# A change to a kernel

A Trainium2 kernel in raw Bass. Each change is traced through the code before it is run; then its result is given, and at the end why.

## The inputs

The reference program's inputs, by name, type and shape:

~~~text
L0_attn_a_x: float32 [4, 512, 128]
L0_attn_a_W1: float32 [128, 256]
L0_attn_a_b1: float32 [256]
L0_attn_a_W2: float32 [128, 256]
L0_attn_a_b2: float32 [256]
L0_attn_a_conv_w: float32 [256, 4]
L0_attn_a_conv_b: float32 [256]
L0_attn_a_A_log: float32 [256, 16]
L0_attn_a_x_proj_w: float32 [256, 96]
L0_attn_a_dt_proj_w: float32 [64, 256]
L0_attn_a_dt_proj_b: float32 [256]
L0_attn_a_D_skip: float32 [256]
L0_attn_a_Wo: float32 [256, 128]
L0_attn_a_bo: float32 [128]
L0_attn_b_Wqkv: float32 [384, 128]
L0_attn_b_bqkv: float32 [384]
L0_attn_b_Wd: float32 [128, 128]
L0_attn_b_bd: float32 [128]
L0_ffn_ln1_g: float32 [128]
L0_ffn_ln1_b: float32 [128]
L0_ffn_ln2_g: float32 [128]
L0_ffn_ln2_b: float32 [128]
L0_ffn_wq: float32 [128, 128]
L0_ffn_bq: float32 [128]
L0_ffn_wk: float32 [128, 128]
L0_ffn_bk: float32 [128]
L0_ffn_wv: float32 [128, 128]
L0_ffn_bv: float32 [128]
L0_ffn_wo: float32 [128, 128]
L0_ffn_bo: float32 [128]
L0_ffn_gate_w: float32 [128, 8]
L0_ffn_gate_b: float32 [8]
L0_ffn_w1: float32 [8, 128, 512]
L0_ffn_b1: float32 [8, 512]
L0_ffn_w2: float32 [8, 512, 128]
L0_ffn_b2: float32 [8, 128]
~~~

## The kernel

This version passes the check below. Parts that the changes do not touch are left out, as marked.

~~~python
from contextlib import ExitStack, contextmanager
import numpy as np
import concourse.bass as bass
import concourse.mybir as mybir
F32 = mybir.dt.float32
BF16 = mybir.dt.bfloat16
ALU = mybir.AluOpType
ACT = mybir.ActivationFunctionType
AX = mybir.AxisListType
P = 128
B, S, H = 4, 512, 128
T = B * S
# ... lines 13 to 15 left out
MLP, N_STATE, DT_RANK, CONV_K = 256, 16, 64, 4
HALVES = MLP // P
NH, HD = 16, 8
E, F = 8, 512
FT = F // P
SCALE = float(HD) ** -0.5
# ... lines 22 to 32 left out
def lay_out(inputs):
# ... lines 34 to 42 left out
    def padded_heads(m):
        wide = np.zeros((GROUPS, GROUP, HEAD_COLS, H), np.float32)
        wide[:, :, :HD] = m.reshape(GROUPS, GROUP, HD, H)
        return wide.reshape(GROUPS, P, H).transpose(1, 0, 2)
    def rotary(fn, other):
        angle = np.tile(np.arange(S, dtype=np.float32), (P, 1))
        return np.where((np.arange(P) % HD < 2)[:, None], fn(angle), np.float32(other)).astype(np.float32)
# ... lines 50 to 56 left out
    rows = {"m_bo": a("bo"), "f_bv": f("bv"), "f_bo": f("bo"), "gate_b": f("gate_b"),
            "d_bv": d("bqkv")[2 * H:], "d_bd": d("bd")}
    arrays = {
        "in_L0_attn_a_x": g["L0_attn_a_x"],
        "vec": np.concatenate([cols[n] for n in VEC], axis=1),
        "rows": np.broadcast_to(np.concatenate([rows[n] for n in ROW])[None, :], (P, NROW)),
# ... lines 63 to 67 left out
        "f_w1": f("w1").transpose(1, 0, 2), "f_w2": f("w2").reshape(E, FT, P, H).transpose(2, 0, 1, 3),
        "f_b2": f("b2"), "countdown": np.tile(E - np.arange(E, dtype=np.float32), (P, 1)),
        "d_wqkv": d("Wqkv").T, "d_wd": padded_heads(d("Wd").T),
        "cos": rotary(np.cos, 1.0), "sin": rotary(np.sin, 0.0) * np.where(np.arange(P) % HD == 0, -1, 1)[:, None].astype(np.float32),
        "head_sum": np.kron(np.eye(NH), np.ones((HD, 1))).astype(np.float32),
        "off_blocks": 1 - np.kron(np.eye(P // 16), np.ones((16, 16))).astype(np.float32),
        "ident_b": np.eye(P).astype(bf16), "mask_up": (np.triu(np.ones((P, P)), 1) * -1e30).astype(bf16),
        "mask_diag4": np.tile(np.triu(np.ones((P, P)), 0) * -1e30, (1, TPB)).astype(bf16),
        "ones_f": np.ones((P, HEAD_COLS), np.float32), "ones": np.ones((PARTS, NH * S), bf16),
# ... lines 77 to 82 left out
def vec(core, name, k=0, n=1):
    c = VEC[name][0] + k
    return core.vec[:, c:c + n]
def row(core, name):
    c, n = ROW[name]
    return core.rows[:, c:c + n]
def load_phase(core, nc):
    loaded = core.sem("x_and_weights_loaded")
    with nc.Block() as block:
        @block.sync
        def _(sp):
            n = 0
            x_tiles = core.dram["in_L0_attn_a_x"].rearrange("b (n p) h -> p (b n) h", p=P)
            for dst, src in [(core.x[:, :, :], x_tiles)] + [(core.w[k], core.dram[k]) for k in core.w]:
                sp.dma_start(dst, src).then_inc(loaded, 16)
                n += 16
            sp.wait_ge(loaded, n)
# ... lines 100 to 102 left out
def mamba_phase(core, nc):
    sem, x_sb = core.sem, core.x
    with ExitStack() as ctx:
        def sb(name, shape, dt=F32):
            return ctx.enter_context(nc.sbuf_tensor("m_" + name, shape, dt))
        ps = ctx.enter_context(nc.psum_tensor("m_ps", [P, 8, 512], F32))
        XT, U_IN, G_IN, XP, DT = 0, 1, 3, 5, 6
# ... lines 110 to 124 left out
        part = sb("part", [32, S], BF16)
        rest = sb("rest", [32, 2, S])
# ... lines 127 to 139 left out
        names = ("passed pad_zeroed a_exp a_ready ln_stats ln_mv ln_var ln_rstd ln_done xT_ps xT_sb proj_ps u_in gate_out "
                 "conv_step conv_out u_out xp_ps dt_sb split dt_ps z_out z_abs e_out one_e_out den_out rden_out "
                 "log_out quot_out log1p_out delta_out du_out b_ps b_sb decay_out drive_out c_ps scan_out hC_out "
                 "y_ps yD_out yg_out o_ps o_added x_out")
        s = {n: sem("m_" + n) for n in names.split()}
        W1, W2, Wx, Wdt, Wo = (core.w[n] for n in ("m_W1", "m_W2", "m_xp", "m_dt", "m_Wo"))
        FREE = {"b_sb": 1, "decay": 2, "drive": 2, "hC_out": 1, "y_ps": 2, "x_out": 1}
        with nc.Block() as block:
            @block.gpsimd
            def _(pool):
# ... lines 150 to 153 left out
                pool.sem_inc(s["drive_out"], FREE["drive"])
                with pool.Fori(0, B) as b:
                    now = bass.ds(b * S, S)
                    pool.wait_ge(s["du_out"], b + 1)
                    for n in range(N_STATE):
# ... lines 159 to 161 left out
                        pool.sem_inc(s["passed"], 1)
                        nc.gpsimd.tensor_tensor(drive[:, n % 2, :, :], du[:, :, now],
                                                b_row[:, n % 2, :].unsqueeze(1).to_broadcast([P, HALVES, S]),
                                                ALU.mult).then_inc(s["drive_out"], 1)
            @block.scalar
            def _(act):
# ... lines 168 to 170 left out
                with act.Fori(0, B) as b:
# ... lines 172 to 182 left out
                    act.sem_inc(s["passed"], 1)
# ... lines 184 to 190 left out
                act.sem_inc(s["b_sb"], FREE["b_sb"])
                with act.Fori(0, B) as b:
                    now = bass.ds(b * S, S)
                    act.wait_ge(s["delta_out"], b + 1)
                    for n in range(N_STATE):
# ... lines 196 to 200 left out
                        act.sem_inc(s["passed"], 1)
# ... lines 202 to 206 left out
            def _(dve):
# ... lines 208 to 210 left out
                with dve.Fori(0, B) as b:
# ... lines 212 to 215 left out
                    dve.sem_inc(s["passed"], 1)
# ... lines 217 to 222 left out
                    for t in range(TPB):
                        last = nc.vector.tensor_scalar(xn[:, t, :], x_sb[:, b * TPB + t, :], mv[:, t, 0:1],
                                                       rstd[:, t:t + 1], ALU.subtract, ALU.mult)
# ... lines 226 to 238 left out
                with dve.Fori(0, B) as b:
# ... lines 240 to 242 left out
                    src = ps[DT_RANK:DT_RANK + 2 * N_STATE, XP, :]
                    nc.vector.tensor_copy(part[:, :], src).then_inc(s["split"], 1)
                    dve.wait_ge(s["split"], 6 * b + 1)
                    nc.vector.tensor_copy(bc[0:32, now], part[:, :])
                    nc.vector.tensor_tensor(rest[:, 0, :], src, part[:, :], ALU.subtract).then_inc(s["split"], 1)
                    dve.wait_ge(s["split"], 6 * b + 2)
                    nc.vector.tensor_copy(part[:, :], rest[:, 0, :]).then_inc(s["split"], 1)
                    dve.wait_ge(s["split"], 6 * b + 3)
                    nc.vector.tensor_copy(bc[32:64, now], part[:, :]).then_inc(s["split"], 1)
                    nc.vector.tensor_tensor(rest[:, 1, :], rest[:, 0, :], part[:, :],
                                            ALU.subtract).then_inc(s["split"], 1)
                    dve.wait_ge(s["split"], 6 * b + 5)
                    nc.vector.tensor_copy(bc[64:96, now], rest[:, 1, :]).then_inc(s["split"], 1)
# ... lines 256 to 287 left out
                dve.sem_inc(s["scan_out"], FREE["decay"])
                dve.sem_inc(s["hC_out"], FREE["hC_out"])
                dve.sem_inc(s["x_out"], FREE["x_out"])
                with dve.Fori(0, B) as b:
                    now = bass.ds(b * S, S)
                    tiles = bass.ds(b * TPB, TPB)
                    for n in range(N_STATE):
# ... lines 295 to 305 left out
                        nc.vector.tensor_tensor(hC[:, n % 2, :, :], h[:, n % 2, :, :],
                                                ps[:, C_BANK, :].unsqueeze(1).to_broadcast([P, HALVES, S]),
# ... lines 308 to 321 left out
                    nc.vector.tensor_tensor(x_sb[:, tiles, :], x_sb[:, tiles, :],
                                            row(core, "m_bo").unsqueeze(1).to_broadcast([P, TPB, H]),
                                            ALU.add).then_inc(s["x_out"], 1)
            @block.tensor
            def _(pe):
# ... lines 327 to 338 left out
                with pe.Fori(0, B) as b:
# ... lines 340 to 350 left out
                    pe.wait_ge(s["split"], 6 * b + 6)
                    pe.wait_ge(s["z_out"], b + 1)
                pe.sem_inc(s["y_ps"], FREE["y_ps"])
                with pe.Fori(0, B) as b:
                    now = bass.ds(b * S, S)
                    def spread(bank, r):
                        return nc.tensor.matmul(ps[:, bank, :], core.pick[:, r:r + 1].to_broadcast([96, P]),
# ... lines 358 to 382 left out
def layer_norm_stats(nc, dve, pool_rstd, src, tiles, buf, s, pre, i):
    for t in range(tiles):
        last = nc.vector.bn_stats(buf["stats"][:, t, :], src(t))
    last.then_inc(s[pre + "_stats"], 1)
    dve.wait_ge(s[pre + "_stats"], i)
    dve.sem_inc(s["passed"], 1)
    for t in range(tiles):
        last = nc.vector.bn_aggr(buf["mv"][:, t, :], buf["stats"][:, t, :])
# ... lines 391 to 394 left out
    for t in range(tiles):
        last = nc.vector.tensor_scalar(buf["out"][:, t, :], src(t), buf["mv"][:, t, 0:1], buf["rstd"][:, t:t + 1],
                                       ALU.subtract, ALU.mult)
# ... lines 398 to 401 left out
                            ALU.pow).then_inc(s[pre + "_rstd"], 1)
LN_NAMES = ("stats", "mv", "var", "rstd", "done")
PARTS = 3
QK_ROWS = PARTS * PARTS * HD
SHIFT_ROWS = QK_ROWS + PARTS
# ... lines 407 to 412 stand in the diff
        def sb(name, shape, dt=F32):
            return ctx.enter_context(nc.sbuf_tensor(tag + name, shape, dt))
        ps = ctx.enter_context(nc.psum_tensor(tag + "ps", [P, 8, 512], F32))
        UP, MAXQ, SCORE, O_BANK, MISC, MOE2 = (0, 1), (2, 3), (0, 2), 4, 5, (6, 7)
        ln = {}
        for n in ("ln0", "ln1", "ln2"):
            ln[n] = {"stats": sb(n + "stats", [P, TPB, 6]), "mv": sb(n + "mv", [P, TPB, 2]),
                     "var_eps": sb(n + "var", [P, TPB]), "rstd": sb(n + "rstd", [P, TPB]),
                     "out": sb(n + "out", [P, TPB, H])}
        hnT = sb("hnT", [P, S])
# ... lines 423 to 430 stand in the diff
        max_rest = sb("max_rest", [NH * TPB, 2, P])
        e_sb = sb("e", [P, 2, GROUP, S])
        o_raw = sb("o_raw", [P, S])
        z_inv = sb("z_inv", [P, TPB, GROUP])
        o_nat = sb("o_nat", [P, TPB, NH, HD])
# ... lines 436 to 439 left out
        top = sb("top", [P, TPB])
        first = sb("first", [P, TPB])
        onehot = sb("onehot", [P, TPB, E])
        onehotT = sb("onehotT", [E, S])
        mid = sb("mid", [P, 2, FT, S])
# ... lines 445 to 451 stand in the diff
        s = {n: core.sem(tag + n) for n in names.split()}
        s.update({n + m: core.sem(tag + n + m) for n in ("ln_", "ln2_") for m in LN_NAMES})
        w = core.w
        q_scr, k_scr, m_scr = core.q_scr, core.k_scr, core.m_scr
        HEADS_Q = NH * TPB
        STEPS = GROUPS * TPB
        PAIRS = GROUP // 2
        AHEAD_AT = 8
        LAST_WITH = 5
        WITH_EXPERT = [range(e * HEADS_Q // (LAST_WITH + 1), (e + 1) * HEADS_Q // (LAST_WITH + 1))
                       if e <= LAST_WITH else () for e in range(E)]
# ... lines 463 to 484 stand in the diff
            def _(sp):
# ... lines 486 to 512 stand in the diff
                    shifts(b)
            @block.scalar
            def _(act):
                act.sem_inc(s["e_out"], 2)
                act.sem_inc(s["o_raw_out"], 1)
                def biased(b):
                    act.wait_ge(s["qk_ps"], b + 1)
                    for i, n in enumerate(("bq", "bk")):
                        nc.scalar.activation(qk[:, i, :], ps[:, MOE2[i], :], ACT.Identity,
                                             bias=vec(core, n)).then_inc(s["qk_sb"], 1)
                def attention(b, ahead):
# ... lines 524 to 527 left out
                    for q in range(STEPS):
                        act.wait_ge(s["pv_ps"], b * STEPS + q + 1)
                        for pair in range(PAIRS):
                            i = q * PAIRS + pair
                            act.wait_ge(s["s_ps"], b * STEPS * PAIRS + i + 1 + 1)
                            nc.scalar.activation(e_sb[:, q % 2, 2 * pair:2 * pair + 2, :],
                                                 ps[:, SCORE[i % 2]:SCORE[i % 2] + 2, :], ACT.Exp,
# ... lines 535 to 553 left out
                            nc.scalar.copy(onehotT[:, :], ps[0:E, MISC, :]).then_inc(s["hotT_sb"], 1)
                biased(0)
                with act.Fori(0, B - 1) as b:
                    attention(b, True)
                    experts(b)
                attention(B - 1, False)
# ... lines 560 to 566 stand in the diff
                dve.sem_inc(s["max_out"], 2)
                dve.sem_inc(s["acc_out"], 2)
                def norms(b):
                    layer_norm_stats(nc, dve, None, lambda t: x_sb[:, b * TPB + t, :], TPB, ln["ln0"], s, "ln", 2 * b + 1)
                    dve.wait_ge(s["ln_done"], 2 * b + 1)
                    layer_norm_stats(nc, dve, None, lambda t: ln["ln0"]["out"][:, t, :], TPB, ln["ln1"], s, "ln", 2 * b + 2)
                def normed(b):
                    dve.wait_ge(s["hT_ps"], b + 1)
                    nc.vector.tensor_scalar(hnT[:, :], ps[:, MISC, :], vec(core, "ln1_g"), vec(core, "ln1_b"),
                                            ALU.mult, ALU.add).then_inc(s["hT_sb"], 1)
                def values(b):
                    dve.wait_ge(s["v_ps"], b + 1)
                    nc.vector.tensor_tensor(v_op[:, :, :, 0:HD],
                                            ps[:, MISC, :].rearrange("p (t h d) -> p t h d", t=TPB, d=HD),
                                            row(core, "f_bv").rearrange("p (h d) -> p h d", d=HD).unsqueeze(1)
                                            .to_broadcast([P, TPB, NH, HD]), ALU.add).then_inc(s["v_sb"], 1)
# ... lines 583 to 587 left out
                def minus_maxima(b):
# ... lines 589 to 592 left out
                    nc.vector.scalar_tensor_tensor(out=max_rest[:, 0, :], in0=minus, scalar=-1.0, in1=max_part[:, 0, :],
                                                   op0=ALU.mult, op1=ALU.subtract).then_inc(s["m_split"], 1)
# ... lines 595 to 597 left out
                    nc.vector.tensor_tensor(max_rest[:, 1, :], max_rest[:, 0, :], max_part[:, 1, :],
                                            ALU.subtract).then_inc(s["m_split"], 1)
                    dve.wait_ge(s["m_split"], 5 * b + 4)
                    nc.vector.tensor_copy(max_part[:, 2, :], max_rest[:, 1, :]).then_inc(s["m_split"], 1)
                def attention(b, ahead):
                    dve.wait_ge(s["ln_done"], 2 * b + 2)
                    nc.vector.tensor_tensor(x2[:, :, :], ln["ln0"]["out"][:, :, :],
                                            row(core, "f_bo").unsqueeze(1).to_broadcast([P, TPB, H]),
# ... lines 606 to 609 left out
                    for g in range(GROUPS):
                        dve.wait_ge(s["oT_ps"], b * GROUPS + g + 2)
                        o_ps = ps[:, MISC, :].rearrange("p (t h c) -> p t h c", t=TPB, c=HEAD_COLS)
                        nc.vector.reciprocal(z_inv[:, :, :], o_ps[:, :, :, HD]).then_inc(s["z_out"], 1)
                        dve.wait_ge(s["z_out"], b * GROUPS + g + 1)
                        nc.vector.tensor_tensor(o_nat[:, :, g * GROUP:(g + 1) * GROUP, :], o_ps[:, :, :, 0:HD],
                                                z_inv[:, :, :].unsqueeze(3).to_broadcast([P, TPB, GROUP, HD]),
# ... lines 617 to 619 left out
                def router(b):
# ... lines 621 to 630 left out
                    nc.vector.tensor_tensor(lg[:, :, :], ps[:, MISC, 0:TPB * E].rearrange("p (t e) -> p t e", t=TPB),
                                            row(core, "gate_b").unsqueeze(1).to_broadcast([P, TPB, E]),
# ... lines 633 to 636 left out
                    nc.vector.tensor_tensor(lg[:, :, :], lg[:, :, :], top[:, :].unsqueeze(2).to_broadcast([P, TPB, E]),
                                            ALU.is_equal).then_inc(s["tie_out"], 1)
                    dve.wait_ge(s["tie_out"], b + 1)
                    down_count = w["countdown"].unsqueeze(1).to_broadcast([P, TPB, E])
# ... lines 641 to 644 left out
                    nc.vector.tensor_tensor(onehot[:, :, :], down_count,
                                            first[:, :].unsqueeze(2).to_broadcast([P, TPB, E]),
                                            ALU.is_equal).then_inc(s["hot_out"], 1)
                def experts(b, ahead):
# ... lines 649 to 662 left out
                                out=acc[:, t, :], in0=ps[:, MOE2[e % 2], t * H:(t + 1) * H], scalar=onehot[:, t, e:e + 1],
                                in1=acc[:, t, :], op0=ALU.mult, op1=ALU.add)
                        last.then_inc(s["acc_out"], 1)
                    dve.wait_ge(s["acc_out"], (b + 1) * (E + 1) + 2)
                    tiles = bass.ds(b * TPB, TPB)
                    nc.vector.tensor_tensor(x_sb[:, tiles, :], x_sb[:, tiles, :], acc[:, :, :],
# ... lines 669 to 674 stand in the diff
                with dve.Fori(0, B - 1) as b:
                    attention(b, True)
                    router(b)
                    experts(b, True)
                attention(B - 1, False)
                router(B - 1)
                experts(B - 1, False)
# ... lines 682 to 688 stand in the diff
                def turn(src, done):
                    for t in range(TPB):
                        last = nc.tensor.transpose(ps[:, MISC, t * P:(t + 1) * P], src(t), core.ident[:, :])
                    last.then_inc(done, 1)
                def turn_normed(b):
                    pe.wait_ge(s["ln_done"], 2 * b + 2)
                    turn(lambda t: ln["ln1"]["out"][:, t, :], s["hT_ps"])
                def project(b):
                    pe.wait_ge(s["hT_sb"], b + 1)
                    for i, n in enumerate(("f_wq", "f_wk")):
                        last = nc.tensor.matmul(ps[:, MOE2[i], :], w[n], hnT[:, :], start=True, stop=True)
                    last.then_inc(s["qk_ps"], 1)
                def project_values(b):
                    for t in range(TPB):
                        last = nc.tensor.matmul(ps[:, MISC, t * H:(t + 1) * H], hnT[:, t * P:(t + 1) * P], w["f_wv"],
                                                start=True, stop=True)
                    last.then_inc(s["v_ps"], 1)
# ... lines 706 to 713 stand in the diff
                def turn_maxima(b):
                    pe.wait_ge(s["v_sb"], b + 1)
                    pe.wait_ge(s["max_out"], (b + 1) * HEADS_Q + 2)
                    pe.sem_inc(s["passed"], 1)
                    nc.tensor.transpose(ps[0:HEADS_Q, MISC, 0:P], row_max[:, :, :].rearrange("p h t -> p (h t)"),
                                        core.ident[:, :]).then_inc(s["mT_ps"], 1)
                def attention(b, ahead):
                    pe.wait_ge(s["m_loaded"], 16 * (b + 1))
                    def scores(q):
                        g, t = q // TPB, q % TPB
                        for pair in range(PAIRS):
                            i = q * PAIRS + pair
# ... lines 726 to 733 stand in the diff
                        pe.wait_ge(s["e_out"], b * STEPS * PAIRS + (q + 1) * PAIRS + 2)
                        if t == 0:
                            pe.wait_ge(s["o_raw_out"], b * GROUPS + g + 1)
                        for hh in range(GROUP):
                            last = nc.tensor.matmul(ps[hh * HEAD_COLS:(hh + 1) * HEAD_COLS, O_BANK, :],
# ... lines 739 to 776 left out
                def experts(b, ahead):
                    def up(e, f):
# ... lines 779 to 781 left out
                        nc.tensor.matmul(ps[:, UP[i % 2], :], w1[:, e, f * P:(f + 1) * P], h2T[:, :],
                                         start=True, stop=True).then_inc(s["up_ps"], 1)
                    def down(e, t):
# ... lines 785 to 788 left out
                        for f in range(FT):
                            last = nc.tensor.matmul(ps[:, MOE2[e % 2], t * H:(t + 1) * H],
                                                    mid[:, e % 2, f, t * P:(t + 1) * P], w2[:, e, f, :],
# ... lines 792 to 794 left out
                    pe.wait_ge(s["weights_in"], 32)
# ... lines 796 to 834 left out
def delta_phase(core, nc):
    x_sb = core.x
    with ExitStack() as ctx:
        def sb(name, shape, dt=F32):
            return ctx.enter_context(nc.sbuf_tensor("d_" + name, shape, dt))
        ps = ctx.enter_context(nc.psum_tensor("d_ps", [P, 8, 512], F32))
        SCORE, MISC, WIDE, Z_BANK, ZT_BANK = (0, 1, 2, 3), 5, (6, 7), (4, 6), (5, 7)
# ... lines 842 to 845 left out
        early = sb("early", [P, 9 * S])
        qk, swap, rest = (early[:, i * S:(i + 2) * S].rearrange("p (i s) -> p i s", i=2) for i in (0, 2, 7))
        part = early[:, 4 * S:7 * S].bitcast(BF16).rearrange("p (i j s) -> p i j s", i=2, j=PARTS)
        e_blk, m_blk, prod, xz_blk = (early[:, i * S:(i + 2) * S].rearrange("p (t i j) -> p t i j", t=TPB, i=BLK)
# ... lines 850 to 852 left out
        k_op = shared[0:96, 0:NH * S // 2].bitcast(BF16).rearrange("p (h s) -> p h s", h=NH)
        vn = sb("vn", [P, TPB, NH, HD])
        row_max = sb("row_max", [P, NH, TPB])
        max_part = sb("max_part", [NH * TPB, PARTS, P], BF16)
# ... lines 857 to 873 left out
        q_op = late[0:96, NH * S // 2:].bitcast(BF16).rearrange("p (h s) -> p h s", h=NH)
        names = ("passed set hT_ps hT_sb qk_ps qk_sb swapped rot1 rot2 rot3 split parts_stored q_loaded k_loaded v_ps v_sb "
# ... lines 876 to 878 left out
                 "o_ps bias_out x_out").split()
# ... lines 880 to 883 left out
        q_scr, k_scr, m_scr = core.q_scr, core.k_scr, core.m_scr
# ... lines 885 to 887 left out
        FREE_SCORES = len(SCORE)
        BLK_STEPS = 2 * (BLK - 1)
# ... lines 890 to 894 left out
        def step_bank(half):
            return ps[:, STEP[half], 0:GROUPS // 2 * P]
        def turn_bank(half):
            return ps[:, TURN[half], 0:GROUPS // 2 * P]
        with nc.Block() as block:
# ... lines 900 to 917 stand in the diff
                    for hd in range(NH):
# ... lines 919 to 949 stand in the diff
                    sp.wait_ge(s["m_split"], 5 * (b + 1))
                    sp.dma_start(m_scr[b].rearrange("j r s -> r j s"), max_part[:, :, :]).then_inc(s["m_stored"], 16)
                    sp.wait_ge(s["m_stored"], 16 * (b + 1))
                    sp.dma_start(q_op[QK_ROWS:SHIFT_ROWS, :, :],
                                 m_scr[b].rearrange("j (h t) s -> j h (t s)", t=TPB)).then_inc(s["m_loaded"], 16)
                    sp.wait_ge(s["e_out"], (b + 1) * SCORES + FREE_SCORES)
# ... lines 956 to 986 left out
            def _(act):
                act.sem_inc(s["e_out"], FREE_SCORES)
                def early(b):
                    act.wait_ge(s["hT_ps"], b + 1)
                    nc.scalar.copy(hT[:, :], ps[:, MISC, :]).then_inc(s["hT_sb"], 1)
                    act.wait_ge(s["qk_ps"], b + 1)
                    for i, n in enumerate(("dbq", "dbk")):
                        nc.scalar.activation(qk[:, i, :], ps[:, WIDE[i], :], ACT.Identity,
                                             bias=vec(core, n)).then_inc(s["qk_sb"], 1)
                def exponentials(b):
# ... lines 997 to 1003 left out
                    for hd in range(NH):
                        e_of = (e_off[:, hd, 0:OFF[1]], e_off[:, hd, OFF[1]:OFF_COLS],
                                e_nat[:, hd, :, :].rearrange("p t j -> p (t j)"))
                        for k, out in enumerate(e_of):
                            i = hd * len(e_of) + k
                            act.wait_ge(s["s_ps"], b * SCORES + i + 1)
                            nc.scalar.activation(out, ps[:, SCORE[i % FREE_SCORES], 0:out.shape[1]], ACT.Exp,
# ... lines 1011 to 1033 left out
                early(0)
                with act.Fori(0, B - 1) as b:
                    exponentials(b)
                    early(b + 1)
# ... lines 1038 to 1041 left out
            def _(dve):
# ... lines 1043 to 1049 left out
                dve.sem_inc(s["max_out"], FREE_SCORES)
                swap_pairs = [i ^ 1 if i % HD < 2 else i for i in range(32)]
                def early(b):
                    layer_norm_stats(nc, dve, None, lambda t: x_sb[:, b * TPB + t, :], TPB, ln, s, "ln", b + 1)
                    dve.wait_ge(s["qk_sb"], 2 * b + 2)
                    dve.sem_inc(s["passed"], 1)
                    nc.vector.stream_shuffle(swap[:, :, :], qk[:, :, :], swap_pairs).then_inc(s["swapped"], 1)
                    dve.wait_ge(s["swapped"], b + 1)
                    nc.vector.tensor_tensor(qk[:, :, :], qk[:, :, :], w["cos"].unsqueeze(1).to_broadcast([P, 2, S]),
                                            ALU.mult).then_inc(s["rot1"], 1)
                    nc.vector.tensor_tensor(swap[:, :, :], swap[:, :, :], w["sin"].unsqueeze(1).to_broadcast([P, 2, S]),
                                            ALU.mult).then_inc(s["rot2"], 1)
                    dve.wait_ge(s["rot1"], b + 1)
                    dve.wait_ge(s["rot2"], b + 1)
                    nc.vector.tensor_tensor(qk[:, :, :], qk[:, :, :], swap[:, :, :], ALU.add).then_inc(s["rot3"], 1)
                    dve.wait_ge(s["rot3"], b + 1)
                    nc.vector.tensor_tensor(swap[:, 0, :], qk[:, 0, :], qk[:, 1, :], ALU.mult).then_inc(s["prod_out"], 1)
                def maxima(b):
                    dve.wait_ge(s["v_ps"], b + 1)
                    nc.vector.tensor_tensor(vn[:, :, :, :],
                                            ps[:, MISC, :].rearrange("p (t h d) -> p t h d", t=TPB, d=HD),
                                            row(core, "d_bv").rearrange("p (h d) -> p h d", d=HD).unsqueeze(1)
                                            .to_broadcast([P, TPB, NH, HD]), ALU.add).then_inc(s["v_sb"], 1)
# ... lines 1073 to 1075 left out
                    for i in range(HEADS_Q):
                        n = (i % TPB + 1) * P
                        dve.wait_ge(s["max_ps"], b * HEADS_Q + i + 1)
                        nc.vector.tensor_reduce(row_max[:, i // TPB, i % TPB:i % TPB + 1],
                                                ps[:, SCORE[i % FREE_SCORES], 0:n], AX.X, ALU.max).then_inc(s["max_out"], 1)
                    dve.wait_ge(s["max_out"], (b + 1) * HEADS_Q + FREE_SCORES)
                    dve.wait_ge(s["sii_sb"], b + 1)
                    nc.vector.tensor_tensor(sii[:, :, :], sii[:, :, :], row_max[:, :, :].rearrange("p h t -> p t h"),
                                            ALU.subtract).then_inc(s["diff_out"], 1)
# ... lines 1085 to 1088 left out
                    nc.vector.scalar_tensor_tensor(out=max_rest[:, 0, :], in0=minus, scalar=-1.0, in1=max_part[:, 0, :],
                                                   op0=ALU.mult, op1=ALU.subtract).then_inc(s["m_split"], 1)
# ... lines 1091 to 1093 left out
                    nc.vector.tensor_tensor(max_rest[:, 1, :], max_rest[:, 0, :], max_part[:, 1, :],
                                            ALU.subtract).then_inc(s["m_split"], 1)
                    dve.wait_ge(s["m_split"], 5 * b + 4)
                    nc.vector.tensor_copy(max_part[:, 2, :], max_rest[:, 1, :]).then_inc(s["m_split"], 1)
                def blocks(b):
                    dve.wait_ge(s["eii_out"], b + 1)
                    dve.wait_ge(s["v_sb"], b + 1)
                    nc.vector.tensor_tensor(vn[:, :, :, :], vn[:, :, :, :],
                                            eii[:, :, :].unsqueeze(3).to_broadcast([P, TPB, NH, HD]),
# ... lines 1103 to 1116 left out
                    done = b * (BLK_STEPS + 2)
# ... lines 1118 to 1121 left out
                    nc.vector.tensor_tensor(m_blk[:, :, :, :], e_blk[:, :, :, :],
                                            zi_blk[:, :, :].unsqueeze(3).to_broadcast([P, TPB, BLK, BLK]),
                                            ALU.mult).then_inc(s["blk_step"], 1)
                    for i in range(1, BLK):
                        dve.wait_ge(s["blk_step"], done + 2 * i - 1)
                        nc.vector.tensor_tensor(prod[:, :, 0:i, 0:i], xT_blk[:, :, 0:i, 0:i],
                                                m_blk[:, :, i, 0:i].unsqueeze(2).to_broadcast([P, TPB, i, i]),
                                                ALU.mult).then_inc(s["blk_step"], 1)
                        dve.wait_ge(s["blk_step"], done + 2 * i)
                        nc.vector.tensor_reduce(xT_blk[:, :, 0:i, i], prod[:, :, 0:i, 0:i], AX.X,
                                                ALU.add).then_inc(s["blk_step"], 1)
                    dve.wait_ge(s["blk_step"], done + BLK_STEPS + 1)
                    nc.vector.tensor_tensor(xz_blk[:, :, :, :], xT_blk[:, :, :, :],
                                            zi_blk[:, :, :].unsqueeze(3).to_broadcast([P, TPB, BLK, BLK]),
                                            ALU.mult).then_inc(s["blk_step"], 1)
                def solve(b):
                    tiles = bass.ds(b * TPB, TPB)
                    dve.wait_ge(s["ln_done"], b + 1)
                    nc.vector.tensor_tensor(x_sb[:, tiles, :], x_sb[:, tiles, :],
                                            row(core, "d_bd").unsqueeze(1).to_broadcast([P, TPB, H]),
# ... lines 1142 to 1147 left out
                    for t in range(TPB):
# ... lines 1149 to 1151 left out
                        if t == 0:
                            dve.wait_ge(s["v_out"], b + 1)
                            nc.vector.tensor_copy(g_nat[:, :, 0:HD], vn[:, t, :, :]).then_inc(s["gn_sb"], 2)
                        else:
# ... lines 1156 to 1158 left out
                            for half in range(2):
                                dve.wait_ge(s["gn_ps"], earlier + half + 1)
                                nc.vector.tensor_tensor(
                                    g_nat[:, heads[half], 0:HD], vn[:, t, heads[half], :],
                                    turn_bank(half).rearrange("p (h c) -> p h c", c=HEAD_COLS)[:, :, 0:HD],
# ... lines 1164 to 1168 left out
                        dve.wait_ge(s["at_sb"], 2 * first + 2)
                        dve.sem_inc(s["passed"], 1)
                        with dve.Fori(1, BLKS) as k:
                            for half in range(2):
                                dve.wait_ge(s["at_ps"], 2 * (first + k) + half + 1)
                                nc.vector.tensor_tensor(of_half(aT, half), step_bank(half), of_half(xg, half),
# ... lines 1175 to 1180 stand in the diff
                    early(b + 1)
                    solve(b)
                maxima(B - 1)
                blocks(B - 1)
                solve(B - 1)
            @block.tensor
            def _(pe):
                pe.wait_ge(s["set"], 4)
                def turn(src, done, n=TPB, bank=MISC):
                    for t in range(n):
                        last = nc.tensor.transpose(ps[:, bank, t * P:(t + 1) * P], src(t), core.ident[:, :])
                    last.then_inc(done, 1)
                def early(b):
                    pe.wait_ge(s["ln_done"], b + 1)
                    turn(lambda t: ln["out"][:, t, :], s["hT_ps"])
                    pe.wait_ge(s["hT_sb"], b + 1)
                    for i in range(2):
                        last = nc.tensor.matmul(ps[:, WIDE[i], :], w["d_wqkv"][:, i * H:(i + 1) * H], hT[:, :],
                                                start=True, stop=True)
                    last.then_inc(s["qk_ps"], 1)
                def maxima(b):
                    for t in range(TPB):
                        last = nc.tensor.matmul(ps[:, MISC, t * H:(t + 1) * H], hT[:, t * P:(t + 1) * P],
                                                w["d_wqkv"][:, 2 * H:3 * H], start=True, stop=True)
                    last.then_inc(s["v_ps"], 1)
                    pe.wait_ge(s["prod_out"], b + 1)
                    pe.wait_ge(s["v_sb"], b + 1)
                    for t in range(TPB):
# ... lines 1209 to 1216 stand in the diff
                        bank = SCORE[i % FREE_SCORES]
                        pe.wait_ge(s["max_out"], b * HEADS_Q + i + 1)
                        nc.tensor.matmul(ps[:, bank, 0:n], q_op[0:QK_ROWS, hd, t * P:(t + 1) * P],
                                         k_op[0:QK_ROWS, hd, 0:n], start=True, stop=False)
                        nc.tensor.matmul(ps[:, bank, t * P:n], w["ident_b"], w["mask_up"],
                                         start=False, stop=True).then_inc(s["max_ps"], 1)
                    pe.wait_ge(s["max_out"], (b + 1) * HEADS_Q + FREE_SCORES)
                    pe.sem_inc(s["passed"], 1)
                    nc.tensor.transpose(ps[0:HEADS_Q, MISC, 0:P], row_max[:, :, :].rearrange("p h t -> p (h t)"),
                                        core.ident[:, :]).then_inc(s["mT_ps"], 1)
                def scores(b):
                    pe.wait_ge(s["m_loaded"], 16 * (b + 1))
                    def of_head(hd):
                        q, k = q_op[0:SHIFT_ROWS, hd, :], k_op[0:SHIFT_ROWS, hd, :]
                        i = b * SCORES + 3 * hd
                        pe.wait_ge(s["e_out"], i + 1)
                        nc.tensor.matmul(ps[:, SCORE[3 * hd % FREE_SCORES], 0:3 * P], k[:, 0:P], q[:, P:S],
                                         start=True, stop=True).then_inc(s["s_ps"], 1)
                        pe.wait_ge(s["e_out"], i + 2)
                        bank = SCORE[(3 * hd + 1) % FREE_SCORES]
# ... lines 1237 to 1240 left out
                        bank = SCORE[(3 * hd + 2) % FREE_SCORES]
# ... lines 1242 to 1275 left out
                    pe.sem_inc(s["passed"], 1)
# ... lines 1277 to 1279 left out
                def solve(b):
# ... lines 1281 to 1292 left out
                    def side_by_side(half, lhs, rhs, done):
# ... lines 1294 to 1299 left out
                        last.then_inc(done, 1)
                    def turn_half(half, src, done):
                        for j, g in enumerate(groups_of(half)):
                            last = nc.tensor.transpose(ps[:, TURN[half], j * P:(j + 1) * P], src[:, g, :], core.ident[:, :])
                        last.then_inc(done, 1)
# ... lines 1305 to 1309 left out
                    for t in range(TPB):
# ... lines 1311 to 1336 left out
                        def turned(half, k, src):
                            pe.wait_ge(s["at_sb"], 2 * (first + k) + half + 1)
                            turn_half(half, src, s["an_ps"])
# ... lines 1340 to 1356 left out
                early(0)
                with pe.Fori(0, B - 1) as b:
                    maxima(b)
                    scores(b)
                    early(b + 1)
# ... lines 1362 to 1378 left out
    core.sem = allocate
    yield
    core.sem = nc.alloc_semaphore
    nc.clear_and_free_semaphores(handles)
    nc.all_engine_barrier()
def build(nc, arrays, layers=(0, 1, 2, 3)):
    core = Core()
    with ExitStack() as ctx:
        core.sem = nc.alloc_semaphore
        core.dram = {}
        for name, a in arrays.items():
            core.dram[name] = nc.dram_tensor(name, a.shape, mybir.dt.from_np(a.dtype), kind="ExternalInput").ap()
        core.out = nc.dram_tensor("out_0", [B, S, H], F32, kind="ExternalOutput").ap()
        def keep(name, shape, dt=F32):
            return ctx.enter_context(nc.sbuf_tensor(name, shape, dt))
        core.x = keep("x", [P, TILES, H])[:, :, :]
        core.minus_half = keep("minus_half", [P, TPB])[:, :]
        core.w = {}
        mamba_weights = ExitStack()
        later = ("in_L0_attn_a_x", "ones", "f_w1", "f_w2")
        for name, a in sorted(arrays.items(), key=lambda item: item[0].startswith("m_")):
            if name not in later:
                core.w[name] = (mamba_weights if name.startswith("m_") else ctx).enter_context(nc.sbuf_tensor("sb_" + name, list(a.shape), mybir.dt.from_np(a.dtype)))[
# ... lines 1402 to 1408 stand in the diff
        core.z_scr = nc.dram_tensor("z_scr", [B, BLKS, NH, TPB, BLK], F32, kind="Internal").ap()
        load_phase(core, nc)
        if 0 in layers:
            with semaphores_of_phase(core, nc):
                mamba_phase(core, nc)
# ... lines 1414 to 1432 left out
~~~

## The check

Each version is built for the chip and then run in the instruction-level simulator with its race detector on. The run must end, and the outputs must be finite and agree with the reference within bounds. A version can fail by a data race, a semaphore race, a deadlock, NaN or inf, wrong values, a read of memory that it has not written, or a refusal by the build. The simulator fills memory that was never written with NaN and refuses most reads of bytes that still belong to an earlier tile. The race detector takes semaphore waits and drains, with what follows from them, as order. Queue order serves between TensorE's matmuls and transposes, except in the row-tile case below; on another engine it does not order a compute instruction's write after an earlier compute instruction's read, whatever the distance. It also counts as data races, when nothing orders them, two engines on one PSUM bank and 32-partition quadrant, reads included; two matmuls from different row tiles of one tiling mode into one bank and quadrant; and two Pool instructions in which different Q7 cores both read or both write the same 16 partitions, the cores being counted from each operand's start partition. A wait on an engine's compute instruction covers its earlier compute instructions. Most reads of SBUF or PSUM bytes last written under another tensor's name are refused, padding included.

## Change 1, to the kernel above

~~~diff
--- before.py
+++ after.py
@@ -407,6 +407,24 @@
 HEAD_COLS = 32
 GROUP = P // HEAD_COLS
 GROUPS = NH // GROUP
+def split_parts(eng, ops, src, part, rest, s, b):
+    done = b * (2 * PARTS - 1)
+    for j in range(PARTS):
+        eng.sem_inc(s["passed"], 1)
+        ops.tensor_copy(part[:, :, j, :], src).then_inc(s["split"], 1)
+        eng.wait_ge(s["split"], done + 2 * j + 1)
+        if j < PARTS - 1:
+            ops.tensor_tensor(rest[j], src, part[:, :, j, :], ALU.subtract).then_inc(s["split"], 1)
+            eng.wait_ge(s["split"], done + 2 * j + 2)
+            src = rest[j]
+def load_operand(sp, operand, parts, which, loaded):
+    for i in range(PARTS):
+        rows = operand[i * PARTS * HD:(i + 1) * PARTS * HD, :, :]
+        if which == 0:
+            source = parts[i:i + 1].to_broadcast([PARTS, HD, NH, S]).rearrange("j d h s -> j d (h s)")
+        else:
+            source = parts.rearrange("j d h s -> (j d) h s")
+        sp.dma_start(rows, source).then_inc(loaded, 16)
 def ffn_phase(core, nc, tag):
     x_sb = core.x
     with ExitStack() as ctx:
@@ -423,8 +441,8 @@
         qk = sb("qk", [P, 2, S])
         part = sb("part", [P, 2, PARTS, S], BF16)
         rest = sb("rest", [P, 2, 2, S])
-        q_op = sb("q_op", [96, NH, S], BF16)
-        k_op = sb("k_op", [96, NH, S], BF16)
+        q_op = sb("q_op", [P, NH, S], BF16)
+        k_op = sb("k_op", [P, NH, S], BF16)
         v_op = sb("v_op", [P, TPB, NH, HEAD_COLS])
         row_max = sb("row_max", [P, NH, TPB])
         max_part = sb("max_part", [NH * TPB, PARTS, P], BF16)
@@ -445,7 +463,7 @@
         acc = sb("acc", [P, TPB, H])
         w1 = sb("w1", [P, E, F])
         w2 = sb("w2", [P, E, FT, H])
-        names = ("passed weights_in ones_set v_zeroed hT_ps hT_sb qk_ps qk_sb split v_ps v_sb parts_stored q_loaded k_loaded "
+        names = ("passed weights_in rows_zeroed ones_in v_zeroed hT_ps hT_sb qk_ps qk_sb split v_ps v_sb parts_stored q_loaded k_loaded "
                  "max_ps max_out mT_ps m_split m_stored m_loaded s_ps e_out pv_ps o_raw_out oT_ps z_out o_out "
                  "on_ps on_sb wo_ps x2_step x2_out h2_ps h2_sb lg_ps lg_out top_out tie_out rank_out pick_out hot_out "
                  "hotT_ps hotT_sb b2_ps acc_out up_ps mid_out down_ps x_out")
@@ -463,22 +481,19 @@
         with nc.Block() as block:
             @block.gpsimd
             def _(pool):
-                def early(b):
+                def early(b, split):
                     layer_norm_rstd(nc, pool, core, ln["ln0"], s, "ln", 2 * b + 1)
                     layer_norm_rstd(nc, pool, core, ln["ln1"], s, "ln", 2 * b + 2)
-                    pool.wait_ge(s["qk_sb"], 2 * b + 2)
-                    for j in range(PARTS):
-                        src = qk[:, :, :] if j == 0 else rest[:, :, j - 1, :]
-                        pool.sem_inc(s["passed"], 1)
-                        nc.gpsimd.tensor_copy(part[:, :, j, :], src).then_inc(s["split"], 1)
-                        pool.wait_ge(s["split"], b * (2 * PARTS - 1) + 2 * j + 1)
-                        if j < PARTS - 1:
-                            nc.gpsimd.tensor_tensor(rest[:, :, j, :], src, part[:, :, j, :],
-                                                    ALU.subtract).then_inc(s["split"], 1)
-                            pool.wait_ge(s["split"], b * (2 * PARTS - 1) + 2 * j + 2)
-                early(0)
+                    if split:
+                        pool.wait_ge(s["qk_sb"], 2 * b + 2)
+                        split_parts(pool, nc.gpsimd, qk[:, :, :], part, (rest[:, :, 0, :], rest[:, :, 1, :]), s, b)
+                early(0, False)
+                for operand in (q_op, k_op):
+                    nc.gpsimd.memset(operand[QK_ROWS // 32 * 32:, :, :].rearrange("p h s -> p (h s)").bitcast(F32),
+                                     0.0).then_inc(s["rows_zeroed"], 1)
+                pool.wait_ge(s["rows_zeroed"], 2)
                 with pool.Fori(0, B - 1) as b:
-                    early(b + 1)
+                    early(b + 1, True)
                     layer_norm_rstd(nc, pool, core, ln["ln2"], s, "ln2", b + 1)
                 layer_norm_rstd(nc, pool, core, ln["ln2"], s, "ln2", B)
             @block.sync
@@ -486,27 +501,25 @@
                 def operands(b):
                     sp.wait_ge(s["split"], (b + 1) * (2 * PARTS - 1))
                     for i, scr in enumerate((q_scr, k_scr)):
-                        sp.dma_start(scr[b].rearrange("j r s -> r j s"), part[:, i, :, :]).then_inc(s["parts_stored"], 16)
-                    sp.wait_ge(s["parts_stored"], 32 * (b + 1))
+                        for j in range(PARTS):
+                            sp.dma_start(scr[b, j].rearrange("d h s -> h d s"), part[:, i, j, :]).then_inc(s["parts_stored"], 16)
+                    sp.wait_ge(s["parts_stored"], 16 * 2 * PARTS * (b + 1))
                     sp.wait_ge(s["s_ps"], b * STEPS * PAIRS + 1)
-                    for i in range(PARTS):
-                        for j in range(PARTS):
-                            r = (i * PARTS + j) * HD
-                            sp.dma_start(q_op[r:r + HD, :, :],
-                                         q_scr[b, i].rearrange("(h d) s -> d h s", d=HD)).then_inc(s["q_loaded"], 16)
-                            sp.dma_start(k_op[r:r + HD, :, :],
-                                         k_scr[b, j].rearrange("(h d) s -> d h s", d=HD)).then_inc(s["k_loaded"], 16)
+                    load_operand(sp, q_op, q_scr[b], 0, s["q_loaded"])
+                    load_operand(sp, k_op, k_scr[b], 1, s["k_loaded"])
                 def shifts(b):
                     sp.wait_ge(s["m_split"], 5 * (b + 1))
                     sp.dma_start(m_scr[b].rearrange("j r s -> r j s"), max_part[:, :, :]).then_inc(s["m_stored"], 16)
                     sp.wait_ge(s["m_stored"], 16 * (b + 1))
                     sp.dma_start(q_op[QK_ROWS:SHIFT_ROWS, :, :],
                                  m_scr[b].rearrange("j (h t) s -> j h (t s)", t=TPB)).then_inc(s["m_loaded"], 16)
-                sp.wait_ge(s["ones_set"], 1)
+                sp.dma_start(w1[:, :, :], core.dram["f_w1"]).then_inc(s["weights_in"], 16)
+                sp.dma_start(w2[:, :, :, :], core.dram["f_w2"]).then_inc(s["weights_in"], 16)
+                sp.wait_ge(s["rows_zeroed"], 2)
+                sp.dma_start(k_op[QK_ROWS:SHIFT_ROWS, :, :],
+                             core.dram["ones"].rearrange("j (h s) -> j h s", h=NH)).then_inc(s["ones_in"], 16)
                 sp.sem_inc(s["s_ps"], 1)
                 operands(0)
-                sp.dma_start(w1[:, :, :], core.dram["f_w1"]).then_inc(s["weights_in"], 16)
-                sp.dma_start(w2[:, :, :, :], core.dram["f_w2"]).then_inc(s["weights_in"], 16)
                 shifts(0)
                 with sp.Fori(1, B) as b:
                     operands(b)
@@ -560,7 +573,6 @@
                 experts(B - 1)
             @block.vector
             def _(dve):
-                nc.vector.memset(k_op[64:96, :, :], 1.0).then_inc(s["ones_set"], 1)
                 nc.vector.memset(v_op[:, :, :, :], 0.0).then_inc(s["v_zeroed"], 1)
                 dve.wait_ge(s["v_zeroed"], 1)
                 nc.vector.memset(v_op[:, :, :, HD:HD + 1], 1.0).then_inc(s["v_zeroed"], 1)
@@ -669,6 +681,8 @@
                                             ALU.add).then_inc(s["x_out"], 1)
                 norms(0)
                 normed(0)
+                dve.wait_ge(s["qk_sb"], 2)
+                split_parts(dve, nc.vector, qk[:, :, :], part, (rest[:, :, 0, :], rest[:, :, 1, :]), s, 0)
                 values(0)
                 maxima(0, range(HEADS_Q))
                 minus_maxima(0)
@@ -682,7 +696,7 @@
             @block.tensor
             def _(pe):
                 pe.wait_ge(s["v_zeroed"], 2)
-                pe.wait_ge(s["ones_set"], 1)
+                pe.wait_ge(s["ones_in"], 16)
                 pe.sem_inc(s["pv_ps"], 2)
                 pe.sem_inc(s["oT_ps"], 1)
                 pe.sem_inc(s["down_ps"], 2)
@@ -706,8 +720,8 @@
                 def for_maximum(b, i):
                     hd, t = i // TPB, i % TPB
                     if i == 0:
-                        pe.wait_ge(s["q_loaded"], 16 * PARTS * PARTS * (b + 1))
-                        pe.wait_ge(s["k_loaded"], 16 * PARTS * PARTS * (b + 1))
+                        pe.wait_ge(s["q_loaded"], 16 * PARTS * (b + 1))
+                        pe.wait_ge(s["k_loaded"], 16 * PARTS * (b + 1))
                     pe.wait_ge(s["max_out"], b * HEADS_Q + i + 1)
                     nc.tensor.matmul(ps[:, MAXQ[i % 2], :], q_op[0:QK_ROWS, hd, t * P:(t + 1) * P],
                                      k_op[0:QK_ROWS, hd, :], start=True, stop=True).then_inc(s["max_ps"], 1)
@@ -726,8 +740,8 @@
                             pe.wait_ge(s["e_out"], b * STEPS * PAIRS + i + 1)
                             for k in range(2):
                                 hd = g * GROUP + 2 * pair + k
-                                last = nc.tensor.matmul(ps[:, SCORE[i % 2] + k, :], k_op[0:SHIFT_ROWS, hd, t * P:(t + 1) * P],
-                                                        q_op[0:SHIFT_ROWS, hd, :], start=True, stop=True)
+                                last = nc.tensor.matmul(ps[:, SCORE[i % 2] + k, :], k_op[:, hd, t * P:(t + 1) * P],
+                                                        q_op[:, hd, :], start=True, stop=True)
                             last.then_inc(s["s_ps"], 1)
                     def weighted(q):
                         g, t = q // TPB, q % TPB
@@ -900,18 +914,11 @@
             @block.gpsimd
             def _(pool):
                 nc.gpsimd.memset(xT[:, :, :, :], 0.0).then_inc(s["set"], 1)
-                def early(b):
+                def early(b, split):
                     layer_norm_rstd(nc, pool, core, ln, s, "ln", b + 1)
-                    pool.wait_ge(s["rot3"], b + 1)
-                    for j in range(PARTS):
-                        src = qk[:, :, :] if j == 0 else rest[:, :, :]
-                        pool.sem_inc(s["passed"], 1)
-                        nc.gpsimd.tensor_copy(part[:, :, j, :], src).then_inc(s["split"], 1)
-                        pool.wait_ge(s["split"], b * (2 * PARTS - 1) + 2 * j + 1)
-                        if j < PARTS - 1:
-                            nc.gpsimd.tensor_tensor(rest[:, :, :], src, part[:, :, j, :],
-                                                    ALU.subtract).then_inc(s["split"], 1)
-                            pool.wait_ge(s["split"], b * (2 * PARTS - 1) + 2 * j + 2)
+                    if split:
+                        pool.wait_ge(s["rot3"], b + 1)
+                        split_parts(pool, nc.gpsimd, qk, part, (rest, rest), s, b)
                 def mask(b):
                     pool.wait_ge(s["e_stored"], 16 * BLKS * (b + 1))
                     pool.wait_ge(s["sums_out"], NH * (b + 1))
@@ -919,31 +926,24 @@
                         nc.gpsimd.tensor_tensor(e_nat[:, hd, :, :], e_nat[:, hd, :, :],
                                                 w["off_blocks"].unsqueeze(1).to_broadcast([P, TPB, P]),
                                                 ALU.mult).then_inc(s["masked"], 1)
-                early(0)
+                early(0, False)
                 with pool.Fori(0, B - 1) as b:
                     mask(b)
                     pool.wait_ge(s["x_stored"], 16 * (b + 1))
-                    early(b + 1)
+                    early(b + 1, True)
                 mask(B - 1)
             @block.sync
             def _(sp):
                 def parts_to_dram(b):
                     sp.wait_ge(s["split"], (b + 1) * (2 * PARTS - 1))
                     for i, scr in enumerate((q_scr, k_scr)):
-                        sp.dma_start(scr[b].rearrange("j r s -> r j s"), part[:, i, :, :]).then_inc(s["parts_stored"], 16)
-                    sp.wait_ge(s["parts_stored"], 32 * (b + 1))
+                        for j in range(PARTS):
+                            sp.dma_start(scr[b, j].rearrange("d h s -> h d s"), part[:, i, j, :]).then_inc(s["parts_stored"], 16)
+                    sp.wait_ge(s["parts_stored"], 16 * 2 * PARTS * (b + 1))
                 def q_operand(b):
-                    for i in range(PARTS):
-                        for j in range(PARTS):
-                            r = (i * PARTS + j) * HD
-                            sp.dma_start(q_op[r:r + HD, :, :],
-                                         q_scr[b, i].rearrange("(h d) s -> d h s", d=HD)).then_inc(s["q_loaded"], 16)
+                    load_operand(sp, q_op, q_scr[b], 0, s["q_loaded"])
                 def k_operand(b):
-                    for i in range(PARTS):
-                        for j in range(PARTS):
-                            r = (i * PARTS + j) * HD
-                            sp.dma_start(k_op[r:r + HD, :, :],
-                                         k_scr[b, j].rearrange("(h d) s -> d h s", d=HD)).then_inc(s["k_loaded"], 16)
+                    load_operand(sp, k_op, k_scr[b], 1, s["k_loaded"])
                     sp.dma_start(k_op[QK_ROWS:SHIFT_ROWS, :, :],
                                  core.dram["ones"].rearrange("j (h s) -> j h s", h=NH)).then_inc(s["k_loaded"], 16)
                 def blocks(b):
@@ -1175,6 +1175,7 @@
                                                         ALU.add).then_inc(s["at_sb"], 1)
                     add_output(TPB - 1)
                 early(0)
+                split_parts(dve, nc.vector, qk, part, (rest, rest), s, 0)
                 with dve.Fori(0, B - 1) as b:
                     maxima(b)
                     blocks(b)
@@ -1209,8 +1210,8 @@
                         last = nc.tensor.matmul(ps[:, MISC, t * NH:(t + 1) * NH], swap[:, 0, t * P:(t + 1) * P],
                                                 w["head_sum"], start=True, stop=True)
                     last.then_inc(s["sii_ps"], 1)
-                    pe.wait_ge(s["q_loaded"], 16 * PARTS * PARTS * (b + 1))
-                    pe.wait_ge(s["k_loaded"], 16 * (PARTS * PARTS + 1) * (b + 1))
+                    pe.wait_ge(s["q_loaded"], 16 * PARTS * (b + 1))
+                    pe.wait_ge(s["k_loaded"], 16 * (PARTS + 1) * (b + 1))
                     for i in range(HEADS_Q):
                         hd, t = i // TPB, i % TPB
                         n = (t + 1) * P
@@ -1402,7 +1403,7 @@
                     tuple(slice(None) for _ in a.shape)]
         core.vec, core.rows, core.ident = core.w["vec"], core.w["rows"], core.w["ident"]
         core.pick = core.w["pick"]
-        core.q_scr, core.k_scr = (nc.dram_tensor(n, [B, PARTS, P, S], BF16, kind="Internal").ap() for n in ("q_scr", "k_scr"))
+        core.q_scr, core.k_scr = (nc.dram_tensor(n, [B, PARTS, HD, NH, S], BF16, kind="Internal").ap() for n in ("q_scr", "k_scr"))
         core.m_scr = nc.dram_tensor("m_scr", [B, PARTS, NH * TPB, P], BF16, kind="Internal").ap()
         core.e_scr = nc.dram_tensor("e_scr", [B, BLKS, NH, TPB, BLK, BLK], F32, kind="Internal").ap()
         core.x_scr = nc.dram_tensor("x_scr", [B, BLKS, NH, TPB, BLK, BLK], F32, kind="Internal").ap()
~~~

### Trace

1. The hunks, in order.
- New `split_parts` (five `split` increments per batch) and `load_operand` (three DMAs of 24 partitions).
- FFN `q_op`, `k_op` grow from 96 to 128 partitions.
- `ones_set` is replaced by `rows_zeroed` and `ones_in`.
- FFN Pool: no split for batch 0; two memsets of rows 64:128.
- FFN SP: six stores per batch into the new scratch layout, `load_operand`, weights moved first, ones by DMA into `k_op[72:75]`.
- FFN DVE: the ones memset is removed; the batch 0 split is added.
- FFN PE: waits on `ones_in`; load counts fall to 48 per batch; score matmuls read all 128 rows.
- Delta Pool and SP: the same split and load changes.
- Delta DVE: the batch 0 split follows `early(0)`.
- Delta PE: new load counts.
- `q_scr`, `k_scr` become `[B, PARTS, HD, NH, S]`.

2. Constants. `QK_ROWS` = 72, `SHIFT_ROWS` = 75, `QK_ROWS // 32 * 32` = 64. Per-partition bytes of `q_op` and `k_op` stay 16·512·2 = 16 KiB each, so SBUF does not grow.

3. `split_parts` counts. For b=0: copy gives 1, wait 1; subtract 2, wait 2; copy 3; subtract 4; copy 5, wait 5. For b=1 the waits are 6..10, for b=3 16..20. SP waits 5, 10, 15, 20. In the FFN `rest[0]` and `rest[1]` give the old sources. In delta both are `rest`, so j=1 is the old in-place subtract, between the waits for 3 and 4. The arithmetic is unchanged.

4. `split` now has two incrementing engines. Can Pool's b=1 increments meet DVE's waits for 1..5, or SP's wait for 5?
- FFN: Pool waits `qk_sb` ≥ 4, from `biased(1)`, which waits `qk_ps` ≥ 2, from `project(1)`, which waits `hT_sb` ≥ 2, from DVE `normed(1)`. That instruction issues after DVE's wait for `split` ≥ 5.
- Delta: Pool waits `rot3` ≥ 2, from DVE `early(1)`, likewise after that wait.
- The increments are totally ordered by these waits.

5. DVE split, inputs. FFN: `dve.wait_ge(s["qk_sb"], 2)` covers both activations of `biased(0)`. `normed(0)` precedes it and feeds `project(0)`, so no cycle forms. Delta: `early(0)` holds `dve.wait_ge(s["rot3"], b + 1)` before the split reads `qk`. Its last instruction reads `qk` and writes `swap[:, 0, :]`, columns 2S:3S of `early`. The split reads 0:2S and writes `part` (4S:7S) and `rest` (7S:9S), which are disjoint from it. Both tensor inputs start at partition 0 in SBUF.

6. Overwrites after the DVE split. Is `biased(1)`'s write of `qk` ordered after the split's reads? By the chain `hT_sb` ≥ 2, `qk_ps` ≥ 2 of step 4 it is. Pool's b=1 write of `part` against SP's b=0 stores: SP waits `parts_stored` ≥ 96 before loading, PE waits `q_loaded` ≥ 48 in `for_maximum(0, 0)`, and `project(1)` comes later in PE's loop (call sites left out). In delta `e_blk`, `m_blk`, `prod`, `xz_blk` alias `early`; the writes of the last three in `blocks(0)` by DVE come after its wait for 5, and they follow `maxima(0)`, whose `max_ps` waits descend from the loads.

7. Pool memsets. Each starts at partition 64, spans 64 partitions, and views 8192 bf16 as 4096 fp32 in SBUF, which Pool may write. Do the two count as different Q7 cores writing the same 16 partitions? Both start at partition 64, so the same core has the same partitions in each. The preceding rstd instruction writes from partition 0, and cores counted from each start would differ on partitions 64:128, but the tensors are different and share no bytes. Whether the detector's rule needs shared bytes the Trainium skill does not say; the lines of `layer_norm_rstd` are left out. This remains a small risk. `pool.wait_ge(s["rows_zeroed"], 2)` separates the memsets from later Pool work.

8. Memsets against the DMAs. Rows 64:72 are loaded by i=2 (rows 48:72), rows 72:75 by the ones DMA and `shifts`. All are issued after `sp.wait_ge(s["rows_zeroed"], 2)`. Is there a cycle? Pool's `early(0, False)` needs only DVE `norms(0)`, which runs before any DVE wait on PE. PE stalls on `ones_in` ≥ 16 until then; `normed(0)` needs PE only afterwards. DVE's `norms(0)` needs only Pool's rstd, issued before the memsets. No cycle.

9. 128-row score matmuls. Rows 0:72 come from the loads, 72:75 from ones and shifts, and 75:128 from the memsets in both operands, so they add 0·0. PE sees the zeros through `ones_in`, issued after `rows_zeroed` ≥ 2. Shifts are covered by `m_loaded`. Batch b's loads wait `s_ps` ≥ b·32+1, which counts the initial increment plus all score pairs of batch b−1. The ones DMA writes rows disjoint from the k loads. The old 72- and 75-row matmuls started at partition 0, as do these.

10. Counts. `parts_stored`: six DMAs, 96(b+1). FFN `q_loaded`, `k_loaded`: three DMAs, 48(b+1), the full count. Delta `k_loaded`: 3+1 DMAs, 64(b+1), matching `16 * (PARTS + 1)`. `weights_in` still reaches 32. The moved `w1`, `w2` loads open the block; the previous phase ends in `nc.all_engine_barrier()`.

11. Store layout. Partition p = h·8+d of `part[:, i, j, :]` goes to `scr[b, j]` viewed `h d s`, shape [16, 8, 512], so element (j, d, h, s) holds part j of head h, dimension d. The SBUF side is [128, 512] with partitions in dim 0 alone, as the Trainium skill page "DMA: Bandwidth & Descriptors" requires. Each destination element is named once.

12. Load layout. Row r = (i·3+j)·8+d must hold q part i and k part j. For k, `(j d) h s` merges strides 8·8192 and 8192 cleanly into 24 rows, identical for each i. For q, `parts[i:i + 1]` broadcast over j with step 0 and viewed [3, 8, 8192] gives row j·8+d = part i. The same page allows a repeating source. Its warning about an outer broadcast of 3 limiting the engine count concerns speed; the semaphore still reaches 16. Runs are 16 KiB and contiguous, few descriptors. Source [3, 8, 8192] and destination [24, 16, 512] hold 196608 elements each but differ in shape, as do the two sides in step 11. Whether the builder accepts such splits is not shown in the printed lines.

13. Weighing. No printed line yields a certain fault. The open risks, in order of meeting: a build refusal of the differently shaped DMA patterns, then the Pool core rule on the memsets. The riskiest new access is the score matmul's read of rows 64:128, closed by `sp.wait_ge(s["rows_zeroed"], 2)` followed by `pe.wait_ge(s["ones_in"], 16)`. The forecast is a pass.

Verdict before the run: it passes the check (chance of passing: 62 in 100).

### Result

The version failed with a data race.

~~~text
RaceCondition: Serialization hazard (Pool instruction with Q7 core 4 writing SBUF partitions 64-79 then Pool instruction with Q7 core 0 writing SBUF partitions 64-79): the earlier instruction is Pool instruction #78 and engine Pool is only synchronized with Pool instructions through #77 when the current instruction issues; two Q7 cores both reading, or both writing, the same 16 SBUF partitions at the same time can corrupt data and hang the Pool engine (seen on trn2 hardware). Make the Pool engine wait for the earlier instruction's completion before it issues the current one.
Earlier instruction:
I-1072 :  PL TensorTensor wait:S[f1_ln_var]>=2 out=[dt.float32@f1_ln1rstd_set:[[4, 128], [1, 4]]] in=[dt.float32@f1_ln1var_set:[[4, 128], [1, 4]], dt.float32@minus_half_set:[[4, 128], [1, 4]]] op=AluOpType.pow  update:S[f1_ln_rstd]++1
Current instruction:
I-1073 :  PL Memset out=[dt.float32@f1_q_op_set+262144:[[4096, 64], [1, 4096]]] mode=Const constant=0  update:S[f1_rows_zeroed]++1
~~~

## Trying a fix

The earlier instruction, Pool #78, is the `pow` of `ln1` in `early(0, False)`. It covers 128 partitions from 0, so core 4 writes 64-79. The current one is the memset of `q_op[QK_ROWS // 32 * 32:]`: 64 partitions from 64, so core 0 writes 64-79. Step 7 of the trace saw the shifted cores but let separate tensors excuse them; the rule counts partitions, not bytes. The change placed the memsets right after `early(0, False)`, and Pool is synchronized only through #77. A Pool wait for #78 is missing. Each of the two `layer_norm_rstd` calls raises `ln_rstd` once, so the wait is for 2. Placed before the loop, it covers both memsets, which share one start. The other printed Pool operands around them start at partition 0, and `rows_zeroed` guards the loop.

~~~diff
--- before.py
+++ after.py
@@ -489,4 +489,5 @@
                         split_parts(pool, nc.gpsimd, qk[:, :, :], part, (rest[:, :, 0, :], rest[:, :, 1, :]), s, b)
                 early(0, False)
+                pool.wait_ge(s["ln_rstd"], 2)
                 for operand in (q_op, k_op):
                     nc.gpsimd.memset(operand[QK_ROWS // 32 * 32:, :, :].rearrange("p h s -> p (h s)").bitcast(F32),
~~~

The wait for `ln_rstd` of 2 is met only when #78 has completed, so cores 4 and 0 no longer overlap on partitions 64-79. Both increments come from Pool itself before the wait, and the next one follows it, so neither a deadlock nor an uncounted increment arises. No space is added. What remains is a fault that the run had not reached: the zeroed rows, the new loads or the DVE splits. Steps 3 to 6 and 8 to 10 support those, so a pass is likely. Chance of passing: 86 in 100.

The patched version passed the check.

The run confirms that the wait for `ln_rstd` of 2 clears the reported race and that the printed check finds no second fault; the patched version was not run on a chip. The patch cures the fault: the added order is the one the rule asks for. It gives up only the overlap of the first memset with the last rstd instruction. No other printed place needs the same mend.

## Why change 1 failed

The check's rule decides: two Pool instructions in which different Q7 cores both write the same 16 partitions need an order between them, whichever bytes they touch. The Trainium skill page "GPSIMD Engine Reference" agrees that consecutive Pool instructions overlap across cores. Before the change, the rstd was followed by `pool.wait_ge(s["qk_sb"], 2 * b + 2)` and a split from partition 0, and the memset of `k_op[64:96, :, :]` ran on the Vector engine.

The trace in hindsight. Step 7 found the pair, answered it with "the tensors are different and share no bytes" and kept it only as a small risk. It left to the skill pages a question that the check answers: different cores that "both read or both write the same 16 partitions", with no mention of bytes. The printed code supplied the rest: `rstd` is `[P, TPB]`, the tail `ALU.pow).then_inc(s[pre + "_rstd"], 1)` ends `layer_norm_rstd` with no wait, and `early(0, False)` skips the `qk_sb` wait.

Step 13 then said that no printed line yields a certain fault, which those lines contradict. Its forecast of a pass was false. It called the score matmul's read the riskiest new access, though the pair of step 7 was the one that failed; the patched version keeps that read and the new DMAs, and it passed. The counts of steps 3, 10 and 12 hold on recount.

To carry over. When a change adds or moves a Pool instruction, or removes a wait between two of them, count the cores from each operand's start partition and compare them with those of the earlier Pool instructions that no wait covers; different starts, 0 and 64 here, can put different cores on the same partitions. The check objects to different cores both writing, or both reading, the same 16 partitions even when the tensors differ.
